# First convolution regrouped by row pair: a column-shifted second copy of x in the upper partitions, two matmuls per output quadrant instead of three, and a reordered TensorE step

A Trainium2 kernel in raw Bass, reviewed for correctness before it was run.

## The reference

~~~python
import numpy as np
import jax
import jax.numpy as jnp
def _softmax(x, axis=-1):
    return jax.nn.softmax(x, axis=axis)
def _gelu(x):
    return jax.nn.gelu(x, approximate=True)
def _silu(x):
    return jax.nn.silu(x)
def _sigmoid(x):
    return jax.nn.sigmoid(x)
def _layernorm(x, axis=-1, eps=1e-5):
    m = jnp.mean(x, axis=axis, keepdims=True)
    v = jnp.var(x, axis=axis, keepdims=True)
    return (x - m) / jnp.sqrt(v + eps)
def _scatter_add(tgt, idx, src, axis=0):
    return tgt.at[idx].add(src)
def _segment_sum(src, seg, n):
    return jax.ops.segment_sum(src, seg, n)
kernel_name = 'mk_conv_seq_d2_conv_nchw16_375fdd'
def setup_inputs(seed: int = 0):
    np.random.seed(seed)
    _w = jnp.asarray
    def _rec_inputs():
        import jax
        import jax.numpy as jnp
        _gk = jax.random.key(seed)
        x = -0.000125 + 0.9999 * jax.random.normal(jax.random.fold_in(_gk, 1), (32, 16, 256, 256), jnp.float32)
        return x
    x = _rec_inputs()
    def _L0_conv_setup():
        import jax, jax.numpy as jnp
        import numpy as np
        C = 16
        HID = 128
        B, H, W = (32, 256, 256)
        key = jax.random.key(seed)
        ks = jax.random.split(key, 6)
        x = jax.random.normal(ks[0], (B, C, H, W), dtype=jnp.float32)
        conv_w = jax.random.normal(ks[1], (C, C, 3, 3), dtype=jnp.float32) * (1.0 / np.sqrt(C * 9))
        w1 = jax.random.normal(ks[2], (HID, C), dtype=jnp.float32) * (1.0 / np.sqrt(C))
        b1 = jax.random.normal(ks[3], (HID,), dtype=jnp.float32) * 0.01
        w2 = jax.random.normal(ks[4], (C, HID), dtype=jnp.float32) * (1.0 / np.sqrt(HID))
        b2 = jax.random.normal(ks[5], (C,), dtype=jnp.float32) * 0.01
        return {'x': x, 'conv_w': conv_w, 'w1': w1, 'b1': b1, 'w2': w2, 'b2': b2}
    _L0_conv_all = _L0_conv_setup()
    _L0_conv_in = {k: v for k, v in _L0_conv_all.items() if k in ('conv_w', 'w1', 'b1', 'w2', 'b2', )}
    del _L0_conv_all
    def _L1_conv_setup():
        import jax, jax.numpy as jnp
        import numpy as np
        def _conv2d_same(x, w, b):
            y = jax.lax.conv_general_dilated(x, w, window_strides=(1, 1), padding=((1, 1), (1, 1)), dimension_numbers=('NCHW', 'OIHW', 'NCHW'))
            return y + b[None, :, None, None]
        key = jax.random.key(seed)
        ks = jax.random.split(key, 5)
        B, C, H, W = (16, 16, 512, 512)
        K = 3
        bound = float(np.sqrt(1.0 / (C * K * K)))
        x = jax.random.normal(ks[0], (B, C, H, W), dtype=jnp.float32)
        w1 = jax.random.uniform(ks[1], (C, C, K, K), minval=-bound, maxval=bound, dtype=jnp.float32)
        b1 = jax.random.uniform(ks[2], (C,), minval=-bound, maxval=bound, dtype=jnp.float32)
        w2 = jax.random.uniform(ks[3], (C, C, K, K), minval=-bound, maxval=bound, dtype=jnp.float32)
        b2 = jax.random.uniform(ks[4], (C,), minval=-bound, maxval=bound, dtype=jnp.float32)
        return {'x': x, 'w1': w1, 'b1': b1, 'w2': w2, 'b2': b2}
    _L1_conv_all = _L1_conv_setup()
    _L1_conv_in = {k: v for k, v in _L1_conv_all.items() if k in ('w1', 'b1', 'w2', 'b2', )}
    del _L1_conv_all
    return {
        "x": x,
        "L0_conv_conv_w": _L0_conv_in["conv_w"],
        "L0_conv_w1": _L0_conv_in["w1"],
        "L0_conv_b1": _L0_conv_in["b1"],
        "L0_conv_w2": _L0_conv_in["w2"],
        "L0_conv_b2": _L0_conv_in["b2"],
        "L1_conv_w1": _L1_conv_in["w1"],
        "L1_conv_b1": _L1_conv_in["b1"],
        "L1_conv_w2": _L1_conv_in["w2"],
        "L1_conv_b2": _L1_conv_in["b2"],
    }
def reference(x, L0_conv_conv_w, L0_conv_w1, L0_conv_b1, L0_conv_w2, L0_conv_b2, L1_conv_w1, L1_conv_b1, L1_conv_w2, L1_conv_b2):
    import jax
    import jax.numpy as jnp
    def _L0_conv_ref(x, conv_w, w1, b1, w2, b2):
        import jax, jax.numpy as jnp
        import numpy as np
        C = 16
        HID = 128
        B, H, W = (32, 256, 256)
        y = jax.lax.conv_general_dilated(x, conv_w, window_strides=(1, 1), padding=((1, 1), (1, 1)), dimension_numbers=('NCHW', 'OIHW', 'NCHW'))
        h = jax.nn.relu(jnp.einsum('bchw,kc->bkhw', y, w1) + b1[None, :, None, None])
        upd = jnp.einsum('bkhw,ck->bchw', h, w2) + b2[None, :, None, None]
        return x + upd
    def _L1_conv_ref(x, w1, b1, w2, b2):
        import jax, jax.numpy as jnp
        import numpy as np
        def _conv2d_same(x, w, b):
            y = jax.lax.conv_general_dilated(x, w, window_strides=(1, 1), padding=((1, 1), (1, 1)), dimension_numbers=('NCHW', 'OIHW', 'NCHW'))
            return y + b[None, :, None, None]
        out = _conv2d_same(x, w1, b1)
        out = jax.nn.relu(out)
        out = _conv2d_same(out, w2, b2)
        return out + x
    def _gn(v, G=8, eps=1e-5):
        B_, C_, H_, W_ = v.shape
        g = v.reshape(B_, G, C_ // G, H_, W_)
        m = jnp.mean(g, axis=(2, 3, 4), keepdims=True)
        s = jnp.var(g, axis=(2, 3, 4), keepdims=True)
        return ((g - m) / jnp.sqrt(s + eps)).reshape(v.shape)
    def _ln_c(v, eps=1e-6):
        m = jnp.mean(v, axis=1, keepdims=True)
        s = jnp.var(v, axis=1, keepdims=True)
        return (v - m) / jnp.sqrt(s + eps)
    def _ln_t(v, eps=1e-5):
        m = jnp.mean(v, axis=-1, keepdims=True)
        s = jnp.var(v, axis=-1, keepdims=True)
        return (v - m) / jnp.sqrt(s + eps)
    def _to_tokens(v):
        B_, C_, H_, W_ = v.shape
        return v.reshape(B_, C_, H_ * W_).transpose(0, 2, 1)
    def _from_tokens(t, like):
        B_, C_, H_, W_ = like.shape
        return t.transpose(0, 2, 1).reshape(B_, C_, H_, W_)
    x = _L0_conv_ref(x, L0_conv_conv_w, L0_conv_w1, L0_conv_b1, L0_conv_w2, L0_conv_b2)
    x = _L1_conv_ref(x, L1_conv_w1, L1_conv_b1, L1_conv_w2, L1_conv_b2)
    return x
_drawn_inputs = setup_inputs
def setup_inputs(seed=0):
    import zlib
    import numpy as np
    out = dict(_drawn_inputs(seed))
    spreads = {}
    factors = {'L0_conv_b1': 8.0, 'L0_conv_b2': 7.696, 'L1_conv_b1': 4.333}
    for name, (base, spread) in spreads.items():
        noise = np.random.default_rng([zlib.crc32(name.encode()), seed]).standard_normal(out[name].shape)
        drawn = base * np.exp(spread * noise) if base else spread * noise
        out[name] = jnp.asarray(drawn.astype(out[name].dtype))
    for name, factor in factors.items():
        out[name] = (out[name] * factor).astype(out[name].dtype)
    return out
~~~

## The kernel before

This version passed the check below.

~~~python
import numpy as np
import concourse.bass as bass
import concourse.mybir as mybir
from contextlib import ExitStack
IMAGES, CH, H, W = 32, 16, 256, 256
HID = 128
SIDE = 2
COLS = SIDE * W
PAIRS = IMAGES // SIDE
ROWS = 6
PITCH = H + 2
BLOCKS = PAIRS * PITCH // ROWS
WP = W + 2
QUAD = 32
P = 128
TAPS = 3
NEW = ROWS * CH
DUOS = ROWS // 2
Y_AT = (64, 96, 0)
LAG = 4
RING = 4
PEELED = 2 * RING
assert PITCH % ROWS == 0 and BLOCKS % RING == 0
def build_program(nc, xt, conv0_w, conv1_w, conv2_w, mix1_w, mix2_w, mix1_b, x1_b, c1_b, out_b,
                  x1_mask, c1_mask, out):
    f32, f32r = mybir.dt.float32, mybir.dt.float32r
    ALU, ACT = mybir.AluOpType, mybir.ActivationFunctionType
    with ExitStack() as ctx:
        def sbuf(name, shape, dt=f32):
            return ctx.enter_context(nc.sbuf_tensor(name, shape, dt))
        def psum(name, shape):
            return ctx.enter_context(nc.psum_tensor(name, shape, f32))
        def sem(name):
            return ctx.enter_context(nc.semaphore(name))
        conv0 = sbuf("conv0", [P, TAPS, P])
        conv1 = sbuf("conv1", [P, TAPS, P])
        conv2 = sbuf("conv2", [P, TAPS, P])
        mix1_raw = sbuf("mix1_raw", [P, 2, HID])
        mix1_hi = sbuf("mix1_hi", [P, 2, HID], f32r)
        mix1 = sbuf("mix1", [P, 2, HID], f32r)
        mix2 = sbuf("mix2", [P, 2, QUAD])
        mix1_bias = sbuf("mix1_bias", [P, 1])
        x1_bias = sbuf("x1_bias", [P, 1])
        c1_bias = sbuf("c1_bias", [P, 1])
        out_bias = sbuf("out_bias", [P, 1])
        x1_keep = sbuf("x1_keep", [P, BLOCKS])
        c1_keep = sbuf("c1_keep", [P, BLOCKS])
        x1_bias_at = sbuf("x1_bias_at", [P, BLOCKS])
        c1_bias_at = sbuf("c1_bias_at", [P, BLOCKS])
        x_in = [sbuf(f"x_in{i}", [P, SIDE, WP]) for i in range(RING)]
        x_b = [sbuf(f"x_b{i}", [NEW, SIDE, W]) for i in range(2)]
        y_parts = [sbuf(f"y_parts{i}", [P, DUOS, COLS], f32r) for i in range(2)]
        hid = [sbuf(f"hid{i}", [P, ROWS, COLS]) for i in range(2)]
        x1 = [sbuf(f"x1_{i}", [P, SIDE, WP]) for i in range(RING)]
        c1 = [sbuf(f"c1_{i}", [P, SIDE, WP]) for i in range(2)]
        out_sb = [sbuf(f"out_sb{i}", [P, SIDE, W]) for i in range(2)]
        y_ps = psum("y_ps", [P, COLS])
        h_ps = [psum(f"h_ps{i}", [P, 2, COLS]) for i in range(2)]
        upd_ps = psum("upd_ps", [P, COLS])
        c1_ps = psum("c1_ps", [P, COLS])
        c2_ps = psum("c2_ps", [P, COLS])
        weights_loaded = sem("weights_loaded")
        x_loaded = [sem(f"x_loaded{i}") for i in range(RING)]
        y_doubled = [sem(f"y_doubled{i}") for i in range(2)]
        stored = [sem(f"stored{i}") for i in range(2)]
        cleared = sem("cleared")
        unused_set = sem("unused_set")
        mix1_split = sem("mix1_split")
        tables_ready = sem("tables_ready")
        y_done = sem("y_done")
        y_hi = sem("y_hi")
        y_lo = sem("y_lo")
        h_done = sem("h_done")
        relu_act = sem("relu_act")
        relu_dve = sem("relu_dve")
        upd_done = sem("upd_done")
        xb_ready = sem("xb_ready")
        x1_ready = sem("x1_ready")
        c1_done = sem("c1_done")
        c1_new = sem("c1_new")
        c1_ready = sem("c1_ready")
        c2_done = sem("c2_done")
        out_ready = sem("out_ready")
        LOADS = 11
        block = ctx.enter_context(nc.Block())
        def exists(n):
            return not isinstance(n, int) or 0 <= n < BLOCKS
        def uses(rnd, k, m):
            return RING // m * rnd + k // m
        def steps(engine, step):
            for k in range(PEELED):
                step(0, k)
            with engine.Fori(PEELED // RING, BLOCKS // RING - 1) as rnd:
                for k in range(RING):
                    step(rnd, k)
            for k in range(BLOCKS - RING, BLOCKS + LAG):
                step(0, k)
        @block.sync
        def _(sp):
            def load_x(n, b):
                first = n * NEW
                edges = xt[bass.ds(first, 8 * CH), :].rearrange("(r c) w -> r c w", c=CH)[0:8:7]
                sp.dma_start(x_in[b][0:NEW].rearrange("p s w -> p (s w)"),
                             xt[bass.ds(first + CH, NEW), :]).then_inc(x_loaded[b], 16)
                sp.dma_start(x_in[b][NEW:P].rearrange("p s w -> p (s w)"),
                             edges).then_inc(x_loaded[b], 16)
            def step(rnd, k):
                t = RING * rnd + k
                if exists(t):
                    sp.wait_ge(y_lo, DUOS * (t + 1))
                    sp.dma_start(y_parts[k % 2][64:P].bitcast(f32),
                                 y_parts[k % 2][0:64].bitcast(f32)).then_inc(y_doubled[k % 2], 16)
                if exists(t + 2) and exists(t - 2):
                    sp.wait_ge(xb_ready, t - 1)
                    load_x(t + 2, (k + 2) % RING)
                if exists(t - LAG):
                    sp.wait_ge(out_ready, t - LAG + 1)
                    first, b = (t - LAG) * NEW, k % 2
                    sp.dma_start(out[bass.ds(first, QUAD), :],
                                 out_sb[b][NEW:P].rearrange("p s w -> p (s w)")).then_inc(stored[b], 16)
                    sp.dma_start(out[bass.ds(first + QUAD, NEW - QUAD), :],
                                 out_sb[b][0:NEW - QUAD].rearrange("p s w -> p (s w)")).then_inc(stored[b], 16)
            load_x(0, 0)
            for dst, src in ((conv0, conv0_w), (mix1_raw, mix1_w), (conv1, conv1_w), (conv2, conv2_w),
                             (mix2, mix2_w), (mix1_bias, mix1_b), (x1_bias, x1_b), (c1_bias, c1_b),
                             (out_bias, out_b), (x1_keep, x1_mask), (c1_keep, c1_mask)):
                sp.dma_start(dst[:], src).then_inc(weights_loaded, 16)
            for n in range(1, RING):
                load_x(n, n)
            steps(sp, step)
            for b in range(2):
                sp.wait_ge(stored[b], 32 * (BLOCKS // 2))
        @block.gpsimd
        def _(pool):
            for tile in (*x1, *c1):
                nc.gpsimd.memset(tile[:], 0.0).then_inc(cleared, 1)
        @block.tensor
        def _(pe):
            def step(rnd, k):
                t = RING * rnd + k
                n_y, n_h, n_upd, n_c1, n_c2 = t, t - 1, t - 2, t - 3, t - 4
                def product(ps, q, weights, src, tap):
                    rows = slice(QUAD * q, QUAD * (q + 1))
                    return nc.tensor.matmul(ps[rows, :], weights[:, tap, rows], src[:, :, tap:tap + W],
                                            start=(tap == 0), stop=(tap == TAPS - 1))
                def y(q, tap):
                    if exists(n_y):
                        return product(y_ps, q, conv0, x_in[k % RING], tap)
                def upd(q, row):
                    if exists(n_upd):
                        return nc.tensor.matmul(upd_ps[QUAD * q:QUAD * (q + 1), :], mix2[:, row, :],
                                                hid[k % 2][:, 2 * q + row, :], start=(row == 0), stop=(row == 1))
                def c1_(q, tap):
                    if exists(n_c1):
                        return product(c1_ps, q, conv1, x1[(k - 3) % RING], tap)
                def c2_(q, tap):
                    if exists(n_c2):
                        return product(c2_ps, q, conv2, c1[k % 2], tap)
                def hidden(duo):
                    if exists(n_h):
                        for row in range(2):
                            last = nc.tensor.matmul(h_ps[(duo + k - 1) % 2][:, row, :], mix1[:, row, :],
                                                    y_parts[(k - 1) % 2][:, duo, :], start=True, stop=True)
                        last.then_inc(h_done, 1)
                if exists(n_y):
                    pe.wait_ge(x_loaded[k % RING], 32 * uses(rnd, k, RING) + 32)
                    if exists(n_y - 1):
                        pe.wait_ge(y_lo, DUOS * n_y)
                if exists(n_upd):
                    pe.wait_ge(relu_act, 2 * (n_upd + 1))
                    pe.wait_ge(relu_dve, n_upd + 1)
                    if exists(n_upd - 1):
                        pe.wait_ge(x1_ready, n_upd)
                for i in range(2):
                    y(0, i), upd(1, i), y(2, i), y(3, i)
                if exists(n_c1):
                    pe.wait_ge(x1_ready, n_c1 + 1)
                    if exists(n_c1 - 1):
                        pe.wait_ge(c1_new, n_c1)
                y(0, 2), c1_(1, 0), y(2, 2)
                if exists(n_y):
                    y(3, 2).then_inc(y_done, 1)
                if exists(n_h):
                    pe.wait_ge(y_doubled[(k - 1) % 2], 16 * uses(rnd, k - 1, 2) + 16)
                    if exists(n_h - 1):
                        pe.wait_ge(relu_act, 2 * n_h)
                hidden(0)
                hidden(1)
                upd(0, 0), c1_(1, 1), upd(2, 0), c1_(3, 0)
                upd(0, 1), c1_(1, 2)
                if exists(n_upd):
                    upd(2, 1).then_inc(upd_done, 1)
                c1_(3, 1)
                if exists(n_c2):
                    pe.wait_ge(c1_ready, n_c2 + 1)
                    if exists(n_c2 - 1):
                        pe.wait_ge(out_ready, n_c2)
                c2_(0, 0), c2_(1, 0), c1_(2, 0), c1_(3, 2)
                if exists(n_h):
                    pe.wait_ge(relu_dve, n_h + 1)
                hidden(2)
                c2_(0, 1), c2_(1, 1), c1_(2, 1), c2_(3, 0)
                c2_(0, 2), c2_(1, 2)
                if exists(n_c1):
                    c1_(2, 2).then_inc(c1_done, 1)
                c2_(3, 1)
                if exists(n_c2):
                    c2_(3, 2).then_inc(c2_done, 1)
            pe.wait_ge(weights_loaded, 16 * LOADS)
            pe.wait_ge(mix1_split, 3)
            pe.wait_ge(unused_set, 2)
            steps(pe, step)
        @block.scalar
        def _(act):
            def relu_hidden(n, b, duo, bank):
                act.wait_ge(h_done, DUOS * n + duo + 1)
                nc.scalar.activation(hid[b][:, 2 * duo:2 * duo + 2, :], h_ps[bank][:], ACT.Relu,
                                     bias=mix1_bias[:, 0:1]).then_inc(relu_act, 1)
            def step(rnd, k):
                t = RING * rnd + k
                if exists(t):
                    act.wait_ge(y_done, t + 1)
                    if exists(t - 2):
                        act.wait_ge(h_done, DUOS * (t - 1))
                    for duo, at in enumerate(Y_AT):
                        nc.scalar.copy(y_parts[k % 2][0:QUAD, duo, :], y_ps[at:at + QUAD, :]).then_inc(y_hi, 1)
                n = t - 1
                if exists(n):
                    if exists(n - 2):
                        act.wait_ge(upd_done, n - 1)
                    relu_hidden(n, (k - 1) % 2, 1, k % 2)
                n = t - 2
                if exists(n):
                    act.wait_ge(x_loaded[(k - 2) % RING], 32 * uses(rnd, k - 2, RING) + 32)
                    if exists(n - 2):
                        act.wait_ge(x1_ready, n - 1)
                    nc.scalar.activation(x_b[k % 2][:], x_in[(k - 2) % RING][0:NEW, :, 1:1 + W], ACT.Identity,
                                         bias=x1_bias_at[0:NEW, bass.ds(n, 1)]).then_inc(xb_ready, 1)
                n = t - 1
                if exists(n):
                    relu_hidden(n, (k - 1) % 2, 2, (k - 1) % 2)
                n = t - 3
                if exists(n):
                    act.wait_ge(c1_done, n + 1)
                    if exists(n - 2):
                        act.wait_ge(c2_done, n - 1)
                    nc.scalar.activation(c1[(k - 3) % 2][:, :, 1:1 + W], wide(c1_ps[:]), ACT.Relu,
                                         bias=c1_bias_at[:, bass.ds(n, 1)],
                                         scale=c1_keep[:, bass.ds(n, 1)]).then_inc(c1_new, 1)
                    act.wait_ge(c1_new, n + 1)
                    nc.scalar.copy(c1[(k - 3) % 2][0:QUAD, :, 1:1 + W],
                                   c1[(k - 4) % 2][NEW:P, :, 1:1 + W]).then_inc(c1_ready, 1)
            act.wait_ge(cleared, RING + 2)
            act.wait_ge(unused_set, 2)
            act.wait_ge(tables_ready, 2)
            steps(act, step)
        @block.vector
        def _(dve):
            def step(rnd, k):
                t = RING * rnd + k
                n = t - 1
                if exists(n):
                    dve.wait_ge(h_done, DUOS * n + 1)
                    if exists(n - 2):
                        dve.wait_ge(upd_done, n - 1)
                    nc.vector.tensor_scalar(hid[(k - 1) % 2][:, 0:2, :], h_ps[(k - 1) % 2][:], mix1_bias[:, 0:1], 0.0,
                                            ALU.add, ALU.max).then_inc(relu_dve, 1)
                if exists(t):
                    for duo, at in enumerate(Y_AT):
                        dve.wait_ge(y_hi, DUOS * t + duo + 1)
                        nc.vector.tensor_tensor(y_parts[k % 2][QUAD:64, duo, :], y_ps[at:at + QUAD, :],
                                                y_parts[k % 2][0:QUAD, duo, :].bitcast(f32),
                                                ALU.subtract).then_inc(y_lo, 1)
                n = t - 2
                if exists(n):
                    dve.wait_ge(upd_done, n + 1)
                    dve.wait_ge(xb_ready, n + 1)
                    if exists(n + 1 - RING):
                        dve.wait_ge(out_ready, n + 2 - RING)
                    b, after = (k - 2) % RING, (k - 1) % RING
                    nc.vector.scalar_tensor_tensor(x1[b][0:NEW, :, 1:1 + W], wide(upd_ps[0:NEW, :]),
                                                   x1_keep[0:NEW, bass.ds(n, 1)], x_b[k % 2][:],
                                                   ALU.mult, ALU.add)
                    nc.vector.scalar_tensor_tensor(x1[after][NEW:P, :, 1:1 + W], wide(upd_ps[64:NEW, :]),
                                                   x1_keep[64:NEW, bass.ds(n, 1)], x_b[k % 2][64:NEW],
                                                   ALU.mult, ALU.add).then_inc(x1_ready, 1)
                n = t - 4
                if exists(n):
                    dve.wait_ge(c2_done, n + 1)
                    if exists(n - 2):
                        dve.wait_ge(stored[k % 2], 32 * uses(rnd, k - 4, 2))
                    nc.vector.scalar_tensor_tensor(out_sb[k % 2][:], wide(c2_ps[:]), out_bias[:, 0:1],
                                                   x1[(k - 4) % RING][:, :, 1:1 + W],
                                                   ALU.add, ALU.add).then_inc(out_ready, 1)
            nc.vector.memset(c1_ps[0:QUAD, :], 0.0).then_inc(unused_set, 1)
            nc.vector.memset(c2_ps[64:NEW, :], 0.0).then_inc(unused_set, 1)
            dve.wait_ge(weights_loaded, 16 * LOADS)
            nc.vector.tensor_copy(mix1_hi[:], mix1_raw[:]).then_inc(mix1_split, 1)
            dve.wait_ge(mix1_split, 1)
            nc.vector.tensor_copy(mix1[0:64], mix1_hi[0:64].bitcast(f32)).then_inc(mix1_split, 1)
            nc.vector.tensor_tensor(mix1[64:P], mix1_raw[64:P], mix1_hi[64:P].bitcast(f32),
                                    ALU.subtract).then_inc(mix1_split, 1)
            nc.vector.tensor_scalar(x1_bias_at[:], x1_keep[:], x1_bias[:, 0:1], None, ALU.mult
                                    ).then_inc(tables_ready, 1)
            nc.vector.tensor_scalar(c1_bias_at[:], c1_keep[:], c1_bias[:, 0:1], None, ALU.mult
                                    ).then_inc(tables_ready, 1)
            dve.wait_ge(cleared, RING + 2)
            steps(dve, step)
def wide(ap):
    return ap.rearrange("p (s w) -> p s w", s=SIDE)
def banded(w, rows_in, rows_out):
    m = np.zeros((P, TAPS, P), w.dtype)
    for i, ri in enumerate(rows_in):
        for o, ro in enumerate(rows_out):
            if ro is not None and 0 <= ri - ro + 1 < TAPS:
                m[i * CH:(i + 1) * CH, :, o * CH:(o + 1) * CH] = w[:, :, ri - ro + 1, :].transpose(1, 2, 0)
    return m
def kernel(x, L0_conv_conv_w, L0_conv_w1, L0_conv_b1, L0_conv_w2, L0_conv_b2,
           L1_conv_w1, L1_conv_b1, L1_conv_w2, L1_conv_b2):
    import concourse.bacc as bacc
    from concourse.bass_utils import run_bass_kernel_spmd
    f = np.float32
    x, cw, w1, b1, w2, b2, d1, e1, d2, e2 = (np.asarray(a) for a in (
        x, L0_conv_conv_w, L0_conv_w1, L0_conv_b1, L0_conv_w2, L0_conv_b2,
        L1_conv_w1, L1_conv_b1, L1_conv_w2, L1_conv_b2))
    tall = np.zeros((1 + PAIRS * PITCH + 8, CH, SIDE, WP), f)
    body = tall[1:1 + PAIRS * PITCH].reshape(PAIRS, PITCH, CH, SIDE, WP)
    body[:, :H, :, :, 1:1 + W] = x.reshape(PAIRS, SIDE, CH, H, W).transpose(0, 3, 2, 1, 4)
    mix1 = np.zeros((P, 2, HID), f)
    for at in range(0, P, QUAD):
        for k in range(2):
            mix1[at + k * CH:at + (k + 1) * CH, k] = w1.T
    mix2 = np.zeros((P, 2, QUAD), f)
    for k in range(2):
        mix2[:, k, k * CH:(k + 1) * CH] = w2.T
    inside = np.arange(BLOCKS * ROWS).reshape(BLOCKS, ROWS) % PITCH
    x1_mask = np.zeros((P, BLOCKS), f)
    x1_mask[:NEW] = np.repeat((inside < H).T, CH, 0)
    inside = (np.arange(BLOCKS * ROWS).reshape(BLOCKS, ROWS) - 1) % PITCH
    c1_mask = np.zeros((P, BLOCKS), f)
    c1_mask[QUAD:] = np.repeat((inside < H).T, CH, 0)
    arrays = {
        "xt": tall.reshape(-1, SIDE * WP),
        "conv0_w": banded(cw, (0, 1, 2, 3, 4, 5, -1, 6), (4, 5, None, None, 0, 1, 2, 3)),
        "conv1_w": banded(d1, (0, 1, 2, 3, 4, 5, -2, -1), (None, None, -1, 0, 1, 2, 3, 4)),
        "conv2_w": banded(d2, (-3, -2, -1, 0, 1, 2, 3, 4), (0, 1, 2, 3, None, None, -2, -1)),
        "mix1_w": mix1, "mix2_w": mix2,
        "mix1_b": b1.reshape(P, 1),
        "x1_b": np.tile(b2, 8).reshape(P, 1), "c1_b": np.tile(e1, 8).reshape(P, 1),
        "out_b": np.tile(e2, 8).reshape(P, 1),
        "x1_mask": x1_mask, "c1_mask": c1_mask,
    }
    nc = bacc.Bacc("TRN2", target_bir_lowering=False, num_devices=1)
    args = {}
    for name, a in arrays.items():
        arrays[name] = a = np.ascontiguousarray(a)
        args[name] = nc.dram_tensor(name, a.shape, mybir.dt.from_np(a.dtype), kind="ExternalInput").ap()
    out = nc.dram_tensor("out", (BLOCKS * NEW, COLS), mybir.dt.float32, kind="ExternalOutput").ap()
    build_program(nc, out=out, **args)
    r = run_bass_kernel_spmd(nc, [arrays], core_ids=[0])
    got = np.asarray(r.results[0]["out"]).reshape(BLOCKS * ROWS, CH, SIDE, W)
    got = got.reshape(PAIRS, PITCH, CH, SIDE, W)[:, 2:].transpose(0, 3, 2, 1, 4)
    return np.ascontiguousarray(got).reshape(IMAGES, CH, H, W)
~~~

## The change

The first 3x3 convolution used one matmul per column tap. For each pair of output rows only four input rows matter, which is 64 partitions, so the other 64 can hold the same rows shifted by one column. One matmul then covers taps 0 and 1, and a second covers tap 2, cutting nine matmuls per block to six. The residual path gets its own copy of x in `x_mid`, and the conv1 and conv2 matmuls are redistributed around the shorter first phase.

~~~diff
--- before.py
+++ after.py
@@ -31,9 +31,9 @@
         def psum(name, shape):
             return ctx.enter_context(nc.psum_tensor(name, shape, f32))
         def sem(name):
             return ctx.enter_context(nc.semaphore(name))
-        conv0 = sbuf("conv0", [P, TAPS, P])
+        conv0 = sbuf("conv0", [P, 2, P])
         conv1 = sbuf("conv1", [P, TAPS, P])
         conv2 = sbuf("conv2", [P, TAPS, P])
         mix1_raw = sbuf("mix1_raw", [P, 2, HID])
         mix1_hi = sbuf("mix1_hi", [P, 2, HID], f32r)
@@ -46,9 +46,10 @@
         x1_keep = sbuf("x1_keep", [P, BLOCKS])
         c1_keep = sbuf("c1_keep", [P, BLOCKS])
         x1_bias_at = sbuf("x1_bias_at", [P, BLOCKS])
         c1_bias_at = sbuf("c1_bias_at", [P, BLOCKS])
-        x_in = [sbuf(f"x_in{i}", [P, SIDE, WP]) for i in range(RING)]
+        x_in = [sbuf(f"x_in{i}", [P, DUOS, SIDE * WP]) for i in range(RING)]
+        x_mid = [sbuf(f"x_mid{i}", [NEW, SIDE, WP]) for i in range(RING)]
         x_b = [sbuf(f"x_b{i}", [NEW, SIDE, W]) for i in range(2)]
         y_parts = [sbuf(f"y_parts{i}", [P, DUOS, COLS], f32r) for i in range(2)]
         hid = [sbuf(f"hid{i}", [P, ROWS, COLS]) for i in range(2)]
         x1 = [sbuf(f"x1_{i}", [P, SIDE, WP]) for i in range(RING)]
@@ -60,8 +61,10 @@
         c1_ps = psum("c1_ps", [P, COLS])
         c2_ps = psum("c2_ps", [P, COLS])
         weights_loaded = sem("weights_loaded")
         x_loaded = [sem(f"x_loaded{i}") for i in range(RING)]
+        x_doubled = [sem(f"x_doubled{i}") for i in range(RING)]
+        mid_loaded = [sem(f"mid_loaded{i}") for i in range(RING)]
         y_doubled = [sem(f"y_doubled{i}") for i in range(2)]
         stored = [sem(f"stored{i}") for i in range(2)]
         cleared = sem("cleared")
         unused_set = sem("unused_set")
@@ -98,15 +101,21 @@
         @block.sync
         def _(sp):
             def load_x(n, b):
                 first = n * NEW
-                edges = xt[bass.ds(first, 8 * CH), :].rearrange("(r c) w -> r c w", c=CH)[0:8:7]
-                sp.dma_start(x_in[b][0:NEW].rearrange("p s w -> p (s w)"),
-                             xt[bass.ds(first + CH, NEW), :]).then_inc(x_loaded[b], 16)
-                sp.dma_start(x_in[b][NEW:P].rearrange("p s w -> p (s w)"),
-                             edges).then_inc(x_loaded[b], 16)
+                for to, rows, at in ((0, 2, 1), (QUAD, 1, 0), (QUAD + CH, 1, 3)):
+                    src = xt[bass.ds(first + at * CH, NEW), :].rearrange("(d q) w -> q d w", d=DUOS)
+                    sp.dma_start(x_in[b][to:to + rows * CH], src[0:rows * CH]).then_inc(x_loaded[b], 16)
+                sp.dma_start(x_mid[b][:].rearrange("p s w -> p (s w)"),
+                             xt[bass.ds(first + CH, NEW), :]).then_inc(mid_loaded[b], 16)
+            def double_x(b, use):
+                sp.wait_ge(x_loaded[b], 48 * use + 48)
+                sp.dma_start(x_in[b][64:P, :, 0:SIDE * WP - 1],
+                             x_in[b][0:64, :, 1:SIDE * WP]).then_inc(x_doubled[b], 16)
             def step(rnd, k):
                 t = RING * rnd + k
+                if exists(t + 1):
+                    double_x((k + 1) % RING, uses(rnd, k + 1, RING))
                 if exists(t):
                     sp.wait_ge(y_lo, DUOS * (t + 1))
                     sp.dma_start(y_parts[k % 2][64:P].bitcast(f32),
                                  y_parts[k % 2][0:64].bitcast(f32)).then_inc(y_doubled[k % 2], 16)
@@ -124,8 +133,9 @@
             for dst, src in ((conv0, conv0_w), (mix1_raw, mix1_w), (conv1, conv1_w), (conv2, conv2_w),
                              (mix2, mix2_w), (mix1_bias, mix1_b), (x1_bias, x1_b), (c1_bias, c1_b),
                              (out_bias, out_b), (x1_keep, x1_mask), (c1_keep, c1_mask)):
                 sp.dma_start(dst[:], src).then_inc(weights_loaded, 16)
+            double_x(0, 0)
             for n in range(1, RING):
                 load_x(n, n)
             steps(sp, step)
             for b in range(2):
@@ -142,11 +152,14 @@
                 def product(ps, q, weights, src, tap):
                     rows = slice(QUAD * q, QUAD * (q + 1))
                     return nc.tensor.matmul(ps[rows, :], weights[:, tap, rows], src[:, :, tap:tap + W],
                                             start=(tap == 0), stop=(tap == TAPS - 1))
-                def y(q, tap):
+                def y(q, part):
                     if exists(n_y):
-                        return product(y_ps, q, conv0, x_in[k % RING], tap)
+                        rows, duo = slice(QUAD * q, QUAD * (q + 1)), Y_AT.index(QUAD * q)
+                        src = x_in[k % RING][:, duo, :].rearrange("p (s w) -> p s w", s=SIDE)
+                        return nc.tensor.matmul(y_ps[rows, :], conv0[:, part, rows], src[:, :, part:part + W],
+                                                start=(part == 0), stop=(part == 1))
                 def upd(q, row):
                     if exists(n_upd):
                         return nc.tensor.matmul(upd_ps[QUAD * q:QUAD * (q + 1), :], mix2[:, row, :],
                                                 hid[k % 2][:, 2 * q + row, :], start=(row == 0), stop=(row == 1))
@@ -162,49 +175,49 @@
                             last = nc.tensor.matmul(h_ps[(duo + k - 1) % 2][:, row, :], mix1[:, row, :],
                                                     y_parts[(k - 1) % 2][:, duo, :], start=True, stop=True)
                         last.then_inc(h_done, 1)
                 if exists(n_y):
-                    pe.wait_ge(x_loaded[k % RING], 32 * uses(rnd, k, RING) + 32)
+                    pe.wait_ge(x_doubled[k % RING], 16 * uses(rnd, k, RING) + 16)
                     if exists(n_y - 1):
                         pe.wait_ge(y_lo, DUOS * n_y)
                 if exists(n_upd):
                     pe.wait_ge(relu_act, 2 * (n_upd + 1))
                     pe.wait_ge(relu_dve, n_upd + 1)
                     if exists(n_upd - 1):
                         pe.wait_ge(x1_ready, n_upd)
-                for i in range(2):
-                    y(0, i), upd(1, i), y(2, i), y(3, i)
-                if exists(n_c1):
-                    pe.wait_ge(x1_ready, n_c1 + 1)
-                    if exists(n_c1 - 1):
-                        pe.wait_ge(c1_new, n_c1)
-                y(0, 2), c1_(1, 0), y(2, 2)
+                y(0, 0), upd(1, 0), y(2, 0), y(3, 0)
+                y(0, 1), upd(1, 1), y(2, 1)
                 if exists(n_y):
-                    y(3, 2).then_inc(y_done, 1)
+                    y(3, 1).then_inc(y_done, 1)
                 if exists(n_h):
                     pe.wait_ge(y_doubled[(k - 1) % 2], 16 * uses(rnd, k - 1, 2) + 16)
                     if exists(n_h - 1):
                         pe.wait_ge(relu_act, 2 * n_h)
                 hidden(0)
                 hidden(1)
-                upd(0, 0), c1_(1, 1), upd(2, 0), c1_(3, 0)
-                upd(0, 1), c1_(1, 2)
+                if exists(n_c1):
+                    pe.wait_ge(x1_ready, n_c1 + 1)
+                    if exists(n_c1 - 1):
+                        pe.wait_ge(c1_new, n_c1)
+                upd(0, 0), c1_(1, 0), upd(2, 0), c1_(3, 0)
+                upd(0, 1), c1_(1, 1)
                 if exists(n_upd):
                     upd(2, 1).then_inc(upd_done, 1)
                 c1_(3, 1)
                 if exists(n_c2):
                     pe.wait_ge(c1_ready, n_c2 + 1)
                     if exists(n_c2 - 1):
                         pe.wait_ge(out_ready, n_c2)
-                c2_(0, 0), c2_(1, 0), c1_(2, 0), c1_(3, 2)
+                c2_(0, 0), c1_(1, 2), c1_(2, 0), c1_(3, 2)
                 if exists(n_h):
                     pe.wait_ge(relu_dve, n_h + 1)
                 hidden(2)
-                c2_(0, 1), c2_(1, 1), c1_(2, 1), c2_(3, 0)
-                c2_(0, 2), c2_(1, 2)
+                c2_(0, 1), c2_(1, 0), c1_(2, 1), c2_(3, 0)
+                c2_(0, 2), c2_(1, 1)
                 if exists(n_c1):
                     c1_(2, 2).then_inc(c1_done, 1)
                 c2_(3, 1)
+                c2_(1, 2)
                 if exists(n_c2):
                     c2_(3, 2).then_inc(c2_done, 1)
             pe.wait_ge(weights_loaded, 16 * LOADS)
             pe.wait_ge(mix1_split, 3)
@@ -230,12 +243,12 @@
                         act.wait_ge(upd_done, n - 1)
                     relu_hidden(n, (k - 1) % 2, 1, k % 2)
                 n = t - 2
                 if exists(n):
-                    act.wait_ge(x_loaded[(k - 2) % RING], 32 * uses(rnd, k - 2, RING) + 32)
+                    act.wait_ge(mid_loaded[(k - 2) % RING], 16 * uses(rnd, k - 2, RING) + 16)
                     if exists(n - 2):
                         act.wait_ge(x1_ready, n - 1)
-                    nc.scalar.activation(x_b[k % 2][:], x_in[(k - 2) % RING][0:NEW, :, 1:1 + W], ACT.Identity,
+                    nc.scalar.activation(x_b[k % 2][:], x_mid[(k - 2) % RING][:, :, 1:1 + W], ACT.Identity,
                                          bias=x1_bias_at[0:NEW, bass.ds(n, 1)]).then_inc(xb_ready, 1)
                 n = t - 1
                 if exists(n):
                     relu_hidden(n, (k - 1) % 2, 2, (k - 1) % 2)
@@ -329,8 +342,11 @@
     mix1 = np.zeros((P, 2, HID), f)
     for at in range(0, P, QUAD):
         for k in range(2):
             mix1[at + k * CH:at + (k + 1) * CH, k] = w1.T
+    bands = banded(cw, (0, 1, -1, 2), (0, 1) * 4)
+    conv0 = np.zeros((P, 2, P), f)
+    conv0[0:64, 0], conv0[64:P, 0], conv0[64:P, 1] = bands[0:64, 0], bands[0:64, 1], bands[0:64, 2]
     mix2 = np.zeros((P, 2, QUAD), f)
     for k in range(2):
         mix2[:, k, k * CH:(k + 1) * CH] = w2.T
     inside = np.arange(BLOCKS * ROWS).reshape(BLOCKS, ROWS) % PITCH
@@ -340,9 +356,9 @@
     c1_mask = np.zeros((P, BLOCKS), f)
     c1_mask[QUAD:] = np.repeat((inside < H).T, CH, 0)
     arrays = {
         "xt": tall.reshape(-1, SIDE * WP),
-        "conv0_w": banded(cw, (0, 1, 2, 3, 4, 5, -1, 6), (4, 5, None, None, 0, 1, 2, 3)),
+        "conv0_w": conv0,
         "conv1_w": banded(d1, (0, 1, 2, 3, 4, 5, -2, -1), (None, None, -1, 0, 1, 2, 3, 4)),
         "conv2_w": banded(d2, (-3, -2, -1, 0, 1, 2, 3, 4), (0, 1, 2, 3, None, None, -2, -1)),
         "mix1_w": mix1, "mix2_w": mix2,
         "mix1_b": b1.reshape(P, 1),
~~~

## The check

The check is the build for the chip, then a run in the instruction-level simulator with its race detector on. The run must end, and the outputs must be finite and agree with the reference within bounds. The ways it can end:

A. it passes
B. a data race: two accesses to the same memory (SBUF, PSUM or DRAM) that nothing orders, a PSUM bank conflict among them
C. a semaphore race: a wait that different increments can meet, or an increment or clear that is not ordered with a wait and can change what the wait sees
D. deadlock or hang: instructions wait on each other for ever, whether the build finds the cycle, the simulator stops, or the run times out
E. NaN or inf turns up in an output or on the way
F. wrong values: finite, but they differ from the reference by more than the check allows
G. a read of memory that was never written or still holds another tile's data, or an access out of bounds
H. the build refuses the kernel: no space, an operand or instruction that the hardware rules do not allow, or a check of the builder such as low-precision accumulation
I. the chip stops the program with an error

## The review, before the run

**Layout of `x_in`.** `xt` row `6n+1+r` holds body row `r` of block n. The three loads use `at` = 1, 0 and 3 with `"(d q) w -> q d w"`. They put rows 2d and 2d+1 on partitions 0–31, row 2d-1 on 32–47 and row 2d+2 on 48–63. This matches `banded(cw, (0, 1, -1, 2), (0, 1) * 4)`. `Y_AT.index(QUAD * q)` sends quadrants 2, 3, 0 to duos 0, 1, 2, the order ACT and DVE read. The last block reads up to `xt` row 4122+3+6 = 4131 of 4137.

**Taps.** Partitions 64–127 hold column j+1 at index j. Part 0 gives taps 0 and 1. Part 1 gives tap 2 from the upper half. `conv0[0:64, 1]` stays zero and multiplies finite data. Both operands remain fp32.

**Unwritten column.** The doubling DMA writes indices 0–514, so index 515 of the upper half is never written. The largest index read is 258+1+255 = 514, so no matmul reads it. At s=0 the largest index is 256, which holds source column 257, so nothing leaks from the second image.

**Order of `x_in` accesses.**
- RAW: SP waits `48 * use + 48`, which is exactly three DMAs of 16, before doubling. PE waits `x_doubled` at `16 * uses + 16`. This is the one ordering carried through an SP-issued DMA, as `y_doubled` already did.
- WAR: at step t SP overwrites the buffer of block t-2 after `xb_ready >= t-1`. ACT increments that after its own `y_done >= t+1`, and PE waited for block t-2's doubling before its y matmuls. The matmul reads and the doubling DMA's read are therefore both finished.
- The doubling of t+1 replaces the upper half of t-3. Step t-1's `xb_ready >= t-2` implies `y_done >= t`, so that read is over too.

**`x_mid`.** ACT waits `mid_loaded` at `16 * uses + 16`, one DMA per use. Its rewrite follows the `xb_ready` of its reader.

**Semaphores.** The next increments on `x_loaded`, `x_doubled` and `mid_loaded` are issued only after the previous waiter has passed. `uses(rnd, k+1, RING)` gives (t+1)//4, and at k=0 `uses(rnd, k-2, RING)` gives rnd-1; both are right. Block 0 is doubled before the steps, and t=686 doubles block 687. `x_loaded` peaks at 48*172 = 8256.

**Deadlock.** PE step t needs SP to begin step t-1, so SP must have finished step t-2. That needs `y_lo >= 3(t-1)`, `xb_ready >= t-3` and `out_ready >= t-5`, all produced in engine step t-2 or earlier. The `x_loaded` wait depends only on DMAs already issued. The moved `c1_new >= t-3` comes from ACT step t-1, which needs nothing beyond PE step t-1.

**PE reorder.** conv1 quadrants 1, 2, 3 and conv2 quadrants 0, 1, 3 each still receive taps 0, 1, 2 in order, nine matmuls apiece. `c1_done`, `c2_done`, `upd_done` and `y_done` remain on the last matmul of their group. The PSUM skill page says a starting matmul clears bits over the bank and the quadrants written, so groups in different quadrants of one bank do not disturb each other.

**PSUM reuse.** `y_ps` is guarded by `y_lo`, `c1_ps` by `c1_new` before `c1_(1, 0)`, `c2_ps` by `out_ready`, and `upd_ps` by `x1_ready`. The `h_ps` waits are unchanged. All eight banks are used as before.

**Space and shapes.** The SBUF buffers total about 109 KB per partition, well within the roughly 208 KiB the SBUF page gives as usable. About 35 semaphores are used. DMA shapes match ([32,3,516], [16,3,516], [64,3,515]), and the dynamic DRAM pattern has three dimensions, as the old edge load had.

The place deserving least trust is the `x_in` reuse chain, because it passes through DMA, PE, ACT and SP. Each link has a wait.

A 0.91, B 0.03, C 0.01, D 0.01, E 0.005, F 0.015, G 0.005, H 0.01, I 0.005

Forecast: A

## The result

The version passed the check.

## Which parts matter

Each of these was run through the same check:

- the change without its part at lines 146 to 166 (from `def y(q, tap):`) of the kernel before: was refused by the build ("AssertionError: matmul output free dimension mismatch: expected 768 (rhs free dimension), but got 512 /   line 95, in steps: step(0, k) /   line 184, in step: y(0, 0), upd(1, 0), y(2, 0), y(3, 0)")
- the change without its part at lines 174 to 198 (from `for i in range(2):`) of the kernel before: was refused by the build ("IndexError: index 2 for dimension 1 is out of range [0, 2) for [128, 2, 128]. Note bass does not support negative indexing. /   line 226, in _: steps(pe, step) /   line 95, in steps: step(0, k)")

## Why

The version passed the check, with the race detector on. The two partial runs show two parts of the change that cannot be left out. They do not test its semaphores.

**What the partial runs decide.** With the part starting at `def y(q, tap):` put back, the old slice `src[:, :, tap:tap + W]` meets an `x_in` of shape `[P, DUOS, SIDE * WP]`. It yields 3 × 256 = 768 columns against an output of 512, and the build refuses it. With the part starting at `for i in range(2):` put back, the old schedule calls `y(0, 2)`. `conv0` now has two parts, so index 2 is out of range. So the matmul source had to change with the tile shape, and the tap schedule with the weight layout. Both runs stop at the build, before any access is ordered or any value is compared.

**Values.** The upper half holds source column j+1 at index j. `conv0[0:64, 0], conv0[64:P, 0], conv0[64:P, 1] = bands[0:64, 0], bands[0:64, 1], bands[0:64, 2]` therefore gives taps 0 and 1 in part 0, and tap 2 in part 1. Rows 0:64 of part 1 stay zero, so the lower half is not counted twice. Non-zero weights there would give finite wrong sums (not run).

**Unwritten column.** The doubling DMA writes `0:SIDE * WP - 1`, that is indices 0 to 514. The highest index a matmul reads is 258 + 256 = 514. A third part at `part = 2` would reach index 515 of the upper half, which is never written (not run).

**Loads to doubling to matmul.** Three loads of 16 meet `sp.wait_ge(x_loaded[b], 48 * use + 48)`. PE then waits `x_doubled[k % RING], 16 * uses(rnd, k, RING) + 16`. Had the first wait kept the old step of 32, the copy could start with a load still in flight (not run).

**Reuse of `x_in`.** SP reloads the buffer of block t-2 after `sp.wait_ge(xb_ready, t - 1)`. ACT increments `xb_ready` later in a step that has already waited `act.wait_ge(y_done, t + 1)`, so the matmuls on block t-2 are finished. PE had waited for that block's doubling, so the copy is finished too. The doubling of block t+1 at SP step t overwrites the upper half left by t-3, and the `xb_ready` wait at SP step t-1 covers it. After the change ACT reads `x_mid` instead of `x_in`. Its `y_done` wait ties `xb_ready` to the matmuls that read `x_in`.

**The moved `x1_ready` wait.** `pe.wait_ge(x1_ready, n_c1 + 1)` and the earlier `pe.wait_ge(x1_ready, n_upd)` both equal t-2 while block t-2 exists. The moved wait matters in step t = 690, where `n_upd` no longer exists and `n_c1` still does. It still stands before `c1_(1, 0)`, as does the `c1_new` wait.

**PSUM groups.** `start` and `stop` still fall on the first and last matmul of each quadrant. Each completion increment stays on the last matmul of its group, and `c2_(1, 2)` is issued before `c2_(3, 2).then_inc(c2_done, 1)`.

**Not settled.** No run tests a removed or weakened wait: the first partial run also put back the old `x_loaded` wait on PE, but it stopped at the build. The ordering argument rests on reading the code and on the whole version's pass. No run shows whether the version is faster.

## On a chip

Speed is open: by the code's shapes, input movement per block grows from about 0.26 MB to about 0.99 MB, in return for three fewer matmuls, and no timing is shown. The doubling DMA reads what three earlier DMAs wrote, and the page "DMA: Bandwidth & Descriptors" of the Trainium skill says that only the full completion count orders this; the 48-per-use wait in the code supplies that count.

## The review in hindsight

The review forecast A, and the version passed. The deciding step was the reuse chain of `x_in`: "ACT increments that after its own `y_done >= t+1`, and PE waited for block t-2's doubling before its y matmuls." It closes both hazards, the matmul read and the copy's read, by following `xb_ready` back to `y_done` now that ACT no longer reads `x_in`. The work on index 515 closed the unwritten-read suspicion with numbers.

One real gap remains. For the reordered conv1 matmuls the review covers `c1_new` and the PSUM bank, but never says what orders their read of `x1` after the `x1_ready` wait was moved. That wait stands just before `c1_(1, 0)`. In steady state it repeats the value t-2 already awaited for `n_upd`, so the conclusion holds.

## What to carry to other kernels

When a tile's layout changes, find every consumer of its shape. Here the matmul source slice and the tap schedule each made the build refuse when left in the old form. When a reader moves to another buffer, check that the semaphore guarding the old buffer's reuse still implies that its remaining readers are done. For a DMA that copies what earlier DMAs wrote, count the loads per use and wait for their full total, and check that no load of a later use can add to the same semaphore before that wait is met.
